# A change to a kernel

A Trainium2 kernel in Tile. Each change is traced through the code before it is run; then its result is given, and at the end why.

## The inputs

The reference program's inputs, by name, type and shape:

~~~text
x: float32 [6250, 128]
src: int32 [100000]
dst: int32 [100000]
edge_attr_128: float32 [100000, 128]
edge_attr_16: float32 [100000, 16]
edge_weight: float32 [100000]
L0_gnn_Wm1: float32 [306, 128]
L0_gnn_bm1: float32 [128]
L0_gnn_Wm2: float32 [128, 128]
L0_gnn_bm2: float32 [128]
L0_gnn_Wm3: float32 [128, 128]
L0_gnn_bm3: float32 [128]
L0_gnn_Wu1: float32 [256, 128]
L0_gnn_bu1: float32 [128]
L0_gnn_Wu2: float32 [128, 128]
L0_gnn_bu2: float32 [128]
L0_gnn_Wi1: float32 [128, 128]
L0_gnn_bi1: float32 [128]
L0_gnn_Wi2: float32 [128, 128]
L0_gnn_bi2: float32 [128]
L1_gnn_att_w: float32 [1, 384]
L1_gnn_att_b: float32 [1]
~~~

## The kernel

This version passes the check below. Parts that the changes do not touch are left out, as marked.

~~~python
from contextlib import ExitStack
import concourse.bass as bass
import concourse.tile as tile
from concourse import mybir
from concourse.masks import make_identity
from concourse._compat import with_exitstack
F32 = mybir.dt.float32
I32 = mybir.dt.int32
AF = mybir.ActivationFunctionType
OP = mybir.AluOpType
AX = mybir.AxisListType
PSUM = bass.MemoryType.PSUM
DRAM = bass.MemoryType.DRAM
P = 128
# ... lines 15 to 49 left out
):
    nc = tc.nc
    N, F = x.shape
    E = src.shape[0]
    NB = (N + P - 1) // P
    NFULL = N // P
    NREM = N - NFULL * P
    CE = 8
    GE = P * CE
    NGF = E // GE
    TAIL = E - NGF * GE
    TP, TCE = 112, 6
    assert F == P and TAIL == TP * TCE and 0 < NREM < P
    NG = NGF + 1
    GROUPS = [(g * GE, P, CE) for g in range(NGF)] + [(NGF * GE, TP, TCE)]
# ... lines 65 to 70 left out
    dram = ctx.enter_context(tc.tile_pool(name="dram", bufs=1, space=DRAM))
# ... lines 72 to 76 left out
    row_lo = dram.tile([2, E], F32, name="row_lo")
    const = ctx.enter_context(tc.tile_pool(name="const", bufs=1))
# ... lines 79 to 82 left out
    part = const.tile([P, 1], F32, name="part")
    nc.gpsimd.iota(part, pattern=[[0, 1]], base=0, channel_multiplier=1,
                   allow_small_or_imprecise_dtypes=True)
    dump = const.tile([P, 1], F32, name="dump")
    nc.vector.tensor_scalar(dump, part, float(N), None, op0=OP.add)
    noff = const.tile([KR, 1], F32, name="noff")
    nc.vector.tensor_scalar(noff, part[:KR], -STEP, None, op0=OP.mult)
# ... lines 90 to 92 left out
    before = const.tile([P, P], F32, name="before")
    nc.vector.tensor_scalar(before, cols, part, None, op0=OP.is_lt)
# ... lines 95 to 140 left out
    with tc.tile_pool(name="init", bufs=1) as init, \
            tc.tile_pool(name="initw", bufs=3) as initw, \
            tc.tile_pool(name="initp", bufs=2, space=PSUM) as initp:
        nc.vector.memset(idc, 0)
        for s, v in enumerate((src, dst)):
            nc.sync.dma_start(idc[:, s, :NGF], v[:NGF * GE].rearrange("(g p c) -> p g c", p=P, c=CE))
            nc.sync.dma_start(idc[:TP, s, NGF, :TCE], v[NGF * GE:].rearrange("(p c) -> p c", c=TCE))
# ... lines 148 to 151 left out
        RP = 80
        raw = init.tile([RP, 2, E // RP], I32, name="raw")
        for s, v in enumerate((src, dst)):
            nc.sync.dma_start(raw[:, s], v.rearrange("(p c) -> p c", p=RP))
        rawlo = init.tile([RP, 2, E // RP], I32, name="rawlo")
        nc.vector.tensor_single_scalar(rawlo, raw, P - 1, OP.bitwise_and)
        for t, r in ((raw, row_id), (rawlo, row_lo)):
# ... lines 159 to 163 left out
        nc.vector.tensor_single_scalar(part_i, idc, 7, OP.arith_shift_right)
        nc.vector.tensor_copy(hif, part_i)
        lo_i = init.tile([P, NG, CE], I32, name="lo_i")
        nc.vector.tensor_single_scalar(lo_i, idc[:, 0], P - 1, OP.bitwise_and)
# ... lines 168 to 175 left out
        for b0 in range(0, NB, 4):
            nb = min(4, NB - b0)
            pt = initp.tile([F, 4, P], F32, name="pt")
            for i in range(nb):
                nc.tensor.transpose(pt[:, i], x_sb[:, b0 + i], ident)
            nc.vector.tensor_copy(xT[:, b0:b0 + nb], pt[:, :nb])
# ... lines 182 to 189 left out
    with tc.tile_pool(name="eload", bufs=2) as eload, \
            tc.tile_pool(name="egat", bufs=3) as egat, \
            tc.tile_pool(name="ework", bufs=2) as ework, \
            tc.tile_pool(name="eout", bufs=6) as eout, \
            tc.tile_pool(name="ep1", bufs=2, space=PSUM) as ep1, \
            tc.tile_pool(name="ep2", bufs=2, space=PSUM) as ep2, \
            tc.tile_pool(name="ep3", bufs=3, space=PSUM) as ep3:
        state = {}
        def fetch(g):
# ... lines 199 to 204 left out
            ids = eload.tile([P, 2, GE], F32, name="ids")
            nc.sync.dma_start(ids[:n, :, :ne], row_id[:, e0:e0 + ne].partition_broadcast(n))
            dist = eload.tile([KR, GE], F32, name="dist")
            nc.sync.dma_start(dist[:, :ne], edge_weight[e0:e0 + ne].partition_broadcast(KR))
# ... lines 209 to 215 left out
            same = ework.tile([P, 2, CE, P], F32, name="same")
            col = idf[:n, :, g, :C]
            nc.vector.tensor_tensor(
                same[:n, :, :C, :n], ids[:n, :, :ne].rearrange("p s (j c) -> p s c j", c=C),
                col[:, :, :, None].to_broadcast([n, 2, C, n]), op=OP.is_equal)
            earlier = ework.tile([P, 2, CE, P], F32, name="earlier", bufs=1)
# ... lines 222 to 227 left out
            nc.vector.tensor_scalar(to[:n, :, :C], col, -1.0, dump[:n], op0=OP.mult, op1=OP.add)
# ... lines 229 to 236 left out
        def messages(g):
            e0, n, C = GROUPS[g]
            vals, ga, gb, same, rows, rbf = state.pop(g)
# ... lines 240 to 242 left out
            nc.vector.tensor_reduce(ew3[:n, g, :C], prod[:n, :C], AX.X, OP.add)
# ... lines 244 to 261 left out
            for c in range(C):
# ... lines 263 to 267 left out
                sums = eout.tile([P, RW + F], F32, name="sums")
# ... lines 269 to 272 left out
                for s, tabs, part_ in ((1, t_dst, sums[:n, :RW]), (0, t_src, sums[:n, RW:])):
                    t = tabs[c % 2]
                    nc.gpsimd.indirect_dma_start(
                        out=t[:, :],
                        out_offset=bass.IndirectOffsetOnAxis(ap=rows[:n, s, c:c + 1], axis=0),
                        in_=part_, in_offset=None, compute_op=OP.add)
# ... lines 279 to 289 left out
    stat = ctx.enter_context(tc.tile_pool(name="stat", bufs=1))
    def layernorm(t, tag):
        for b in range(NB):
            st = stat.tile([P, 6], F32, name="st", bufs=4)
            nc.vector.bn_stats(st, t[:, b])
            nc.vector.bn_aggr(mv[:, b], st)
        rstd = stat.tile([P, NB], F32, name="rstd")
        nc.scalar.activation(rstd, mv[:, :, 1], AF.Sqrt, bias=eps)
        nc.vector.reciprocal(rstd, rstd)
        for b in range(NB):
            nc.vector.tensor_scalar(t[:, b], t[:, b], mv[:, b, 0:1], rstd[:, b:b + 1],
                                    op0=OP.subtract, op1=OP.mult)
    CB = 7
    assert NB % CB == 0
    with tc.tile_pool(name="nload", bufs=2) as nload, \
            tc.tile_pool(name="nwork", bufs=2) as nwork, \
            tc.tile_pool(name="np", bufs=1, space=PSUM) as npp:
        for b0 in range(0, NB, 4):
            nb = min(4, NB - b0)
            rs = slice(b0 * P, (b0 + nb) * P)
# ... lines 310 to 314 left out
            rc = nwork.tile([P, 4], F32, name="rc")
# ... lines 316 to 319 left out
            pt = npp.tile([F, 4, P], F32, name="pt", bufs=2)
            pc = npp.tile([1, 4, P], F32, name="pc")
            for i in range(nb):
                nc.tensor.transpose(pt[:, i], agg[:, i, :F], ident)
                nc.tensor.matmul(pc[:, i], lhsT=agg[:, i, 2 * F:], rhs=ident, start=True, stop=True)
            aT = nwork.tile([F, 4, P], F32, name="aT")
            nc.scalar.copy(aT[:, :nb], pt[:, :nb])
            cT = nwork.tile([1, 4, P], F32, name="cT")
# ... lines 328 to 331 left out
            oT = nwork.tile([F, 4, P], F32, name="oT")
# ... lines 333 to 336 left out
            u1 = nwork.tile([F, 4, P], F32, name="u1")
# ... lines 338 to 340 left out
            u2 = nwork.tile([F, 4, P], F32, name="u2")
            nc.vector.tensor_scalar(u2[:, :nb], pv[:, :nb], bu2c, None, op0=OP.add)
            pw = npp.tile([F, 4, P], F32, name="pw")
            nc.tensor.matmul(pw[:, :nb], lhsT=wi1, rhs=u2[:, :nb], start=True, stop=True)
            u3 = nwork.tile([F, 4, P], F32, name="u3")
            nc.scalar.activation(u3[:, :nb], pw[:, :nb], AF.Silu, bias=bi1c)
            py = npp.tile([P, 4, F], F32, name="py")
# ... lines 348 to 353 left out
        n2 = stat.tile([P, NB], F32, name="n2")
        for b0 in range(0, NB, CB):
            xb = x1[:, b0:b0 + CB]
            for other, to in ((xb, n2), (attw[:, 0:1].to_broadcast([P, CB, F]), a_t[:, 0]),
                              (attw[:, 1:2].to_broadcast([P, CB, F]), a_t[:, 1])):
                sq = nwork.tile([P, CB, F], F32, name="sq")
                nc.vector.tensor_mul(sq, xb, other)
                nc.vector.tensor_reduce(to[:, b0:b0 + CB], sq, AX.X, OP.add)
        pn = stat.tile([P, NB], F32, name="pn")
        nc.scalar.activation(pn, n2, AF.Sqrt)
        nc.vector.tensor_scalar(pn, pn, MIN_NORM, None, op0=OP.max)
        y = stat.tile([P, NB], F32, name="y")
        nc.vector.tensor_scalar(y, pn, CLIP, None, op0=OP.min)
        lp = stat.tile([P, NB], F32, name="lp")
        lm = stat.tile([P, NB], F32, name="lm")
# ... lines 369 to 371 left out
        nc.vector.tensor_scalar(lp, lp, 0.5, None, op0=OP.mult)
        y2 = stat.tile([P, NB], F32, name="y2")
        se = stat.tile([P, NB], F32, name="se")
        nc.vector.tensor_mul(y2, y, y)
        nc.vector.tensor_scalar(se, y2, 1.0 / 7, 1.0 / 5, op0=OP.mult, op1=OP.add)
        nc.vector.tensor_mul(se, se, y2)
        nc.vector.tensor_scalar(se, se, 1.0 / 3, None, op0=OP.add)
        nc.vector.tensor_mul(se, se, y2)
        nc.vector.tensor_scalar(se, se, 1.0, None, op0=OP.add)
        nc.vector.tensor_mul(se, se, y)
        near = stat.tile([P, NB], F32, name="near")
# ... lines 383 to 390 left out
    with tc.tile_pool(name="aload", bufs=2) as aload, \
            tc.tile_pool(name="awork", bufs=2) as awork, \
            tc.tile_pool(name="ap1", bufs=3, space=PSUM) as ap1, \
            tc.tile_pool(name="ap2", bufs=1, space=PSUM) as ap2:
        pS = ap2.tile([P, 2, NB], F32, name="pS")
        for g, (e0, n, C) in enumerate(GROUPS):
            ne = n * C
            los = aload.tile([P, 2, GE], F32, name="los")
            nc.sync.dma_start(los[:, :, :ne], row_lo[:, e0:e0 + ne].partition_broadcast(P))
            ohT = awork.tile([P, 2, CE, P], F32, name="ohT")
            nc.vector.tensor_scalar(ohT[:, :, :C, :n],
                                    los[:, :, :ne].rearrange("p s (j c) -> p s c j", c=C),
                                    part, None, op0=OP.is_equal)
            hot = awork.tile([P, CE, 3, NB], F32, name="hot")
            for s in range(2):
                nc.vector.tensor_tensor(
                    hot[:n, :C, 1 - s], cols[:n, None, :NB].to_broadcast([n, C, NB]),
                    hif[:n, s, g, :C, None].to_broadcast([n, C, NB]), op=OP.is_equal)
            lo = awork.tile([P, CE, P], F32, name="lo")
            nc.vector.tensor_tensor(
                lo[:n, :C], cols[:n, None, :].to_broadcast([n, C, P]),
                lof[:n, g, :C, None].to_broadcast([n, C, P]), op=OP.is_equal)
            pg = ap1.tile([P, CE, 2, 64], F32, name="pg")
            for c in range(C):
                for s in range(2):
                    nc.tensor.matmul(pg[:n, c, 1 - s, :NB], lhsT=ohT[:, s, c, :n], rhs=a_t[:, s],
                                     start=True, stop=True)
            pick = awork.tile([P, CE, 2, NB], F32, name="pick")
            nc.vector.tensor_mul(pick[:n, :C], pg[:n, :C, :, :NB], hot[:n, :C, 0:2])
            lg = awork.tile([P, CE], F32, name="lg")
            nc.vector.tensor_reduce(lg[:n, :C], pick[:n, :C].rearrange("p c s b -> p c (s b)"),
                                    AX.X, OP.add)
# ... lines 423 to 426 left out
            for c in range(C):
                nc.tensor.matmul(pS, lhsT=lo[:n, c], rhs=hot[:n, c, 1:3],
                                 start=(g == 0 and c == 0), stop=(g == NG - 1 and c == C - 1))
        nc.vector.tensor_copy(att_sum, pS)
    with tc.tile_pool(name="fload", bufs=3) as fload, tc.tile_pool(name="fwork", bufs=2) as fwork:
        rc = stat.tile([P, NB], F32, name="rc")
        nc.vector.tensor_scalar(rc, att_sum[:, 0], 1.0, None, op0=OP.max)
        nc.vector.reciprocal(rc, rc)
        f1 = stat.tile([P, NB], F32, name="f1")
        nc.vector.tensor_scalar(f1, att_sum[:, 1], 1.0, None, op0=OP.add)
        nc.vector.tensor_mul(f1, f1, s_log)
        n2 = stat.tile([P, NB], F32, name="n2b")
        for b0 in range(0, NB, CB):
            sl = slice(b0, b0 + CB)
# ... lines 441 to 452 left out
            nc.vector.tensor_reduce(n2[:, sl], sq, AX.X, OP.add)
        nrm = stat.tile([P, NB], F32, name="nrm")
        nc.scalar.activation(nrm, n2, AF.Sqrt)
        un = stat.tile([P, NB], F32, name="un")
        nc.vector.tensor_scalar(un, nrm, MIN_NORM, None, op0=OP.max)
        fac = stat.tile([P, NB], F32, name="fac")
# ... lines 459 to 461 left out
        xn = stat.tile([P, NB], F32, name="xn")
# ... lines 463 to 465 left out
        nc.vector.tensor_scalar(xn, xn, MAXNORM, None, op0=OP.mult)
        nc.vector.tensor_mul(fac, fac, xn)
        for b0 in range(0, NB, CB):
            sl = slice(b0, b0 + CB)
# ... lines 470 to 474 left out
W = 64
WE = 256
# ... lines 477 to 479 left out
def early(g, half):
    if left(g) == EARLY[g % 3][half]:
        return None
    return EARLY[g % 3][half]
# ... lines 484 to 513 left out
):
    nc = tc.nc
    with tc.tile_pool(name="verdict", bufs=1) as verdict:
# ... lines 517 to 525 left out
def window_path(ctx, tc, bad, x, src, dst, edge_attr, edge_weight, Wm1, bm1, Wm2, bm2, Wm3, bm3,
# ... lines 527 to 531 left out
    E = src.shape[0]
    NB = (N + P - 1) // P
# ... lines 534 to 539 left out
    GE = 4 * WE
    NG = (E + GE - 1) // GE
    NWIN = (E + WE - 1) // WE
    LAST = E - (NWIN - 1) * WE
    TAIL = E - (NG - 1) * GE
    assert F == P and 0 < NREM < P and LAST % 2 == 0 and LAST < WE and WE - LAST <= E
    assert N + GE - TAIL + (NG * 4 - NWIN) * 0 > 0 and N + WE - LAST <= ROWS and NG <= P
# ... lines 547 to 549 left out
    dram = ctx.enter_context(tc.tile_pool(name="dram", bufs=1, space=DRAM))
# ... lines 551 to 558 left out
    def stretch(g):
        return sum(g >= lo for lo, _, _ in GENS) - 1
    def table_of(g, b):
        return early_of[stretch(g) > 0][b + g % 2 * 3] if b < 3 else lates_of[stretch(g)][b - 3 + g % 2 * 5]
    row_lo = dram.tile([NG, 2, GE], BF16, name="row_lo")
    row_rel = dram.tile([NG, GE], BF16, name="row_rel")
    const = ctx.enter_context(tc.tile_pool(name="const", bufs=1))
    ident = const.tile([P, P], F32, name="ident")
    make_identity(nc, ident)
    part = const.tile([P, 1], F32, name="part")
    nc.gpsimd.iota(part, pattern=[[0, 1]], base=0, channel_multiplier=1,
                   allow_small_or_imprecise_dtypes=True)
    caps = const.tile([P, len(GENS), 8], F32, name="caps")
    dumps = const.tile([P, len(GENS), 2, 8], F32, name="dumps")
    nc.vector.memset(caps[:, 0, :3], float(LO))
    nc.vector.memset(caps[:, 1:, :3], float(FIRST[0]))
    for j, (_, cap, _) in enumerate(GENS):
        nc.vector.memset(caps[:, j, 3:], float(cap))
        for b0, n, lo in ((0, 3, LOW + NB * HI if j else NB * LO), (3, 5, NB * cap)):
            nc.gpsimd.iota(dumps[:, j, :, b0:b0 + n], pattern=[[n * P, 2], [P, n]], base=lo,
                           channel_multiplier=1, allow_small_or_imprecise_dtypes=True)
    cols = const.tile([P, P], F32, name="cols")
    nc.gpsimd.iota(cols, pattern=[[1, P]], base=0, channel_multiplier=0,
                   allow_small_or_imprecise_dtypes=True)
    cols_b = const.tile([P, P], BF16, name="cols_b")
    nc.vector.tensor_copy(cols_b, cols)
    beside = ctx.enter_context(tc.tile_pool(name="beside", bufs=1, space=PSUM)).tile([P, 4, P], F32, name="beside")
    nc.vector.tensor_copy(beside[:, 0], cols)
    cols_p = beside[:, 0]
    ones = const.tile([1, P], F32, name="ones")
    nc.vector.memset(ones, 1.0)
    ones_b = const.tile([P, P], BF16, name="ones_b")
    nc.vector.memset(ones_b, 1.0)
    tri = const.tile([P, P], BF16, name="tri")
    nc.vector.tensor_scalar(tri, cols, part, None, op0=OP.is_gt)
    upto = const.tile([P, P], BF16, name="upto")
# ... lines 595 to 600 stand in the diff
    def later(t, w):
        waiting.append(lambda: nc.gpsimd.dma_start(t, w))
    def weight(w, name):
        t = const.tile([P, F], F32, name=name)
        later(t, w)
        return t
    def column(b, name):
        t = const.tile([F, 1], F32, name=name)
        later(t, b[:, None])
        return t
    def row(b, name):
        t = const.tile([1, F], F32, name=name)
        later(t, b[None, :])
        return t
    wm1n = const.tile([P, 2, F], F32, name="wm1n")
    nc.scalar.dma_start(wm1n, Wm1[:2 * F].rearrange("(s k) f -> k s f", s=2))
    until = ExitStack()
    sent = until.enter_context(tc.tile_pool(name="sent", bufs=1, side="right"))
    NL = 12
    lws = [sent.tile([P, F], F32, name=f"lw{i}") for i in range(NL)]
    nc.vector.memset(lws[0], 0.0)
    later(lws[0][KR:KR + RADIAL], Wm1[2 * F:])
    wm2 = weight(Wm2, "wm2")
    bm1c = column(bm1, "bm1c")
    bm2x = const.tile([P, F], F32, name="bm2x")
    later(bm2x, bm2[None, :].to_broadcast([P, F]))
# ... lines 627 to 629 left out
    nc.vector.tensor_scalar(third, part.to_broadcast([P, P]), 3.0, None, op0=OP.is_lt)
# ... lines 631 to 678 left out
    def fills(t, cap, lo):
# ... lines 680 to 683 left out
        for r in range(lo, cap, 32):
# ... lines 685 to 702 left out
    def bias_rows(pool, bx, bp):
        b3 = split3(pool, bx, [P, F], "bs")
        sum3, pick3 = (pool.tile([P, F], F32, name=n) for n in ("sum3", "pick3"))
        for i in range(3):
            is_i = pool.tile([P, 1], F32, name="is_i")
            nc.vector.tensor_scalar(is_i, part, float(i), None, op0=OP.is_equal)
            nc.vector.tensor_scalar(pick3 if i else sum3, b3[i], is_i, None, op0=OP.mult)
# ... lines 710 to 716 left out
    def extent(g):
        nk = windows(g)
        ne = min(GE, E - g * GE)
        return nk, ne // WE, ne
    def load(g):
        nk, nf, ne = extent(g)
        e0 = g * GE
        near = eload.tile([P, GE], F32, name="near")
        near_d = near[:KR].bitcast(BF16)[:, :GE]
        if nf < nk:
            nc.vector.memset(near[KR:], 0.0)
        nc.sync.dma_start(near_d, row_rel[g].partition_broadcast(KR))
        nc.sync.dma_start(near[KR:, :ne], edge_weight[e0:e0 + ne].partition_broadcast(KR))
        ids[g] = near
    def load_attr(g):
        nk, nf, ne = extent(g)
        e0 = g * GE
# ... lines 734 to 747 left out
    with tc.tile_pool(name="init", bufs=1) as init, \
            tc.tile_pool(name="initw", bufs=3) as initw, \
            tc.tile_pool(name="initp", bufs=2, space=PSUM) as initp:
# ... lines 751 to 755 left out
        raw = init.tile([NG, 2, GE], I32, name="raw")
        R0 = 96
        assert R0 == NG - 2 and NG * GE - E < GE
        nc.gpsimd.iota(raw[R0:, 0, TAIL:], pattern=[[1, GE - TAIL]], base=N, channel_multiplier=0)
        nc.vector.memset(raw[R0:, 1, TAIL:], -1)
        for lo, hi in ((0, 8), (8, 24), (24, NB)):
            nc.sync.dma_start(xs[:112, lo:hi], xv[:112, lo:hi])
            nc.sync.dma_start(xs[112:P - 1, lo:hi], xv[112:, lo:hi])
            nc.sync.dma_start(xs[P - 1:, lo:min(hi, XL)],
                              x[(P - 1) * NB + lo:(P - 1) * NB + min(hi, XL)][None])
        for s, v in enumerate((src, dst)):
            nc.scalar.dma_start(raw[:R0, s], v[:R0 * GE].rearrange("(g e) -> g e", e=GE))
            nc.scalar.dma_start(raw[R0:NG - 1, s], v[None, R0 * GE:(NG - 1) * GE])
            nc.scalar.dma_start(raw[NG - 1:, s, :TAIL], v[None, (NG - 1) * GE:])
# ... lines 770 to 776 left out
        rawf = init.tile([NG, 2, GE], F32, name="rawf")
# ... lines 778 to 802 left out
        def least():
            nc.vector.tensor_scalar(gone, dw, 0.0, 1e6, op0=OP.is_lt, op1=OP.mult)
            nc.vector.tensor_add(gone, gone, dw)
        def bases():
            nc.vector.tensor_sub(mx, mx, base)
            nc.vector.tensor_scalar(base, base, 0.0, float(ROWS - W), op0=OP.max, op1=OP.min)
            nc.vector.tensor_reduce(wide, mx, AX.X, OP.max)
            nc.vector.tensor_scalar(badc[:NG], wide, float(W), None, op0=OP.is_ge)
# ... lines 811 to 823 left out
        def upper(s):
            nc.vector.tensor_single_scalar(ti, (src_i, dst_i)[s], 7, OP.arith_shift_right)
            nc.vector.tensor_copy(hif[:, s], ti)
        def rest():
            nc.vector.tensor_single_scalar(ti, src_i, P - 1, OP.bitwise_and)
            nc.vector.tensor_copy(lof, ti)
            nc.vector.tensor_scalar(behind, hif[:, 0, :, NG - 1], float(NB), 1e4,
                                    op0=OP.is_ge, op1=OP.mult)
            nc.vector.tensor_add(hif[:, 0, :, NG - 1], hif[:, 0, :, NG - 1], behind)
        def begins():
            for b0, b1, lo, hi_, cap in [(0, 3, 0, NG, LO)] + [
                    (3, 8, GENS[j][0], GENS[j + 1][0] if j + 1 < len(GENS) else NG, GENS[j][1])
                    for j in range(len(GENS))]:
                nc.vector.tensor_scalar(first[:, b0:b1, lo:hi_], hif[:, 0, b0:b1, lo:hi_], float(cap),
                                        None, op0=OP.mult)
        def copy_lws():
            for lw in lws[1:]:
                nc.vector.tensor_copy(lw, lws[0])
        def lower(s):
            rb = init.tile([NG, 4, 2, P], BF16, name="rb", bufs=2)
            nc.scalar.copy(rb, raw[:, s].rearrange("g (k p c) -> g k c p", k=4, c=2))
            nc.scalar.dma_start(row_lo[:, s], rb.rearrange("g k c p -> g (k c p)"))
        pieces = [
            lambda: nc.vector.tensor_copy(rawf[:, 0], raw[:, 0]),
            lambda: turn(0),
            lambda: nc.vector.tensor_copy(rawf[:, 1], raw[:, 1]),
            lambda: nc.vector.tensor_reduce(mx, dw, AX.X, OP.max),
            least,
            lambda: nc.vector.tensor_reduce(base, gone, AX.X, OP.min),
            bases, spread, relative, lambda: turn(1), lambda: upper(0), lambda: upper(1), rest, begins,
# ... lines 854 to 860 stand in the diff
            if r < len(rounds):
                b0, nb = rounds[r]
                pt = initp.tile([F, 4, P], F32, name="pt")
                for i in range(nb):
                    nc.tensor.transpose(pt[:, i], xs[:, b0 + i], ident)
                nc.scalar.copy(xT[:, b0:b0 + nb], pt[:, :nb])
        clear_sums = [lambda i=i, lo=lo: nc.scalar.copy(
            acc[:, i, lo:lo + 800].rearrange("p (a b) -> p a b", a=2),
            zrow[:, None, :400].to_broadcast([P, 2, 400])) for i in (0, 2) for lo in range(0, ROWS, 800)]
        turn_x(0)
        for s in range(2):
            if s:
                load(0)
                load_attr(0)
                load(1)
            for r, (b0, nb) in enumerate(rounds):
                if s == 0:
                    turn_x(r + 1)
                if r % 2 == 0:
                    pj_sb = initw.tile([P, 8, F], F32, name="pj_sb")
                pj = initp.tile([P, 4, F], F32, name="pj")
                for i in range(nb):
                    nc.tensor.matmul(pj[:, i], lhsT=xT[:, b0 + i], rhs=wm1n[:, s],
                                     start=True, stop=True)
                at = b0 % 8
                if s == 0:
                    nc.vector.tensor_copy(pj_sb[:, at:at + nb], pj[:, :nb])
                else:
                    nc.scalar.copy(pj_sb[:, at:at + nb], pj[:, :nb])
                    if r < 8:
                        clear_sums.pop(0)()
                if r % 2 or r == len(rounds) - 1:
                    lo = b0 - at
                    nc.sync.dma_start(tabs[s][:, lo:lo + at + nb], pj_sb[:, :at + nb])
                if s or r >= 3:
                    for _ in range(1):
                        if pieces:
                            pieces.pop(0)()
# ... lines 899 to 902 left out
    with tc.tile_pool(name="ework", bufs=2, reuse_waits="tile") as ework, \
            tc.tile_pool(name="ep1", bufs=2, reuse_waits="tile", space=PSUM) as ep1, \
            tc.tile_pool(name="ep2", bufs=2, reuse_waits="tile", space=PSUM) as ep2, \
            tc.tile_pool(name="ep3", bufs=2, reuse_waits="tile", space=PSUM) as ep3, \
            tc.tile_pool(name="eslot", bufs=1, reuse_waits="tile", space=PSUM) as eslot:
        gas, feats, hots, hid1, hid2, sums, his = ({} for _ in range(7))
# ... lines 909 to 915 left out
        def load_rows(g):
            _, at = nc.values_load_multi_w_load_instructions(
                base_i[0:1, g, :windows(g)], engines=(ET.SP,), min_val=0, max_val=ROWS - W,
                skip_runtime_bounds_check_because="clamped")
            for k in range(windows(g)):
                nc.sync.dma_start(lws[(4 * g + k) % NL][:W], p_dst[bass.ds(at[k], W)])
# ... lines 922 to 931 left out
        def prepare(g, half):
            nk = windows(g)
            near = ids[g]
            if half == 0:
                hi = ework.tile([P, 8, NB], BF16, name="hi")
                nc.vector.tensor_tensor(hi, cols_p[:, None, :NB].to_broadcast([P, 8, NB]),
                                        hif[:, 0, :, g, None].to_broadcast([P, 8, NB]),
                                        op=OP.is_equal)
# ... lines 940 to 949 left out
            nd = near[:KR].bitcast(BF16)[:, :GE].rearrange("p (k c j) -> p k c j", k=4, c=2)
            k0, k1 = 2 * half, min(2 * half + 2, nk)
            nc.vector.tensor_scalar(feat[:KR, k0:k1], nd[:, k0:k1], part[:KR], None, op0=OP.is_equal)
            if half == 0:
# ... lines 954 to 962 left out
        def place(g):
            j = stretch(g)
            prod = ework.tile([P, 8, NB], F32, name="prods", bufs=1)
            hi = his.pop(g)
# ... lines 967 to 972 left out
            nc.vector.tensor_reduce(slot, prod, AX.X, OP.add)
            over = ework.tile([P, 8], F32, name="over")
            part2 = ework.tile([P, 3], F32, name="part2")
            nc.vector.tensor_tensor(over, slot, caps[:, j], op=OP.is_ge)
            if j:
                nc.vector.tensor_scalar(part2, hif[:, 0, :3, g], float(HI - LO), float(LOW - LO),
                                        op0=OP.mult, op1=OP.add)
                nc.vector.scalar_tensor_tensor(part2, slot[:, :3], float(LO), part2,
                                               op0=OP.is_ge, op1=OP.mult)
# ... lines 982 to 984 left out
            nc.vector.scalar_tensor_tensor(slot, over, 1e6, slot, op0=OP.mult, op1=OP.add)
            nc.vector.tensor_tensor(to_i[:, :, g], slot, dumps[:, j, g % 2], op=OP.min)
            if g + 1 == GENS[1][0]:
                most = ework.tile([P, 1], F32, name="most")
                nc.vector.tensor_reduce(most, counts[:, 0], AX.X, OP.max)
                nc.vector.tensor_scalar(most, most, float(LO), None, op0=OP.is_gt)
                nc.vector.tensor_tensor(badc, badc, most, op=OP.max)
            for q, (end, cap, lo) in enumerate((
                    (NG,) + FIRST, (GENS[j + 1][0] if j + 1 < len(GENS) else NG,) + GENS[j][1:])):
                if g + 1 == end:
                    most = ework.tile([P, 1], F32, name="most")
                    nc.vector.tensor_reduce(most, counts[:, q], AX.X, OP.max)
                    nc.vector.tensor_scalar(most, most, float(cap), None, op0=OP.is_gt)
                    nc.vector.tensor_tensor(badc, badc, most, op=OP.max)
                    nc.vector.tensor_reduce(most, counts[:, q, :NB - 1], AX.X, OP.min)
                    nc.vector.tensor_scalar(most, most, float(lo), None, op0=OP.is_lt)
                    nc.vector.tensor_tensor(badc, badc, most, op=OP.max)
                    nc.vector.memset(counts[:, q], 0.0)
        def hot_of(g):
            nk = windows(g)
            hot = ework.tile([P, 8, W], F32, name="hot")
            nc.vector.tensor_tensor(
                hot[:, :2 * nk], cols_p[:, None, :W].to_broadcast([P, 2 * nk, W]),
                rel[:, :2 * nk, g, None].to_broadcast([P, 2 * nk, W]), op=OP.is_equal)
            hot_b = ework.tile([P, 4, W], BF16, name="hot_b")
            nc.vector.tensor_add(hot_b[:, :nk], hot[:, :2 * nk:2], hot[:, 1:2 * nk:2])
            hots[g] = hot, hot_b
        def weigh(g):
# ... lines 1013 to 1017 left out
            nc.vector.tensor_reduce(ew3[:, :n, g], prod[:, :n], AX.X, OP.add)
# ... lines 1019 to 1034 left out
        def layer2(i):
# ... lines 1036 to 1039 left out
            h1 = hid1.pop(i)
# ... lines 1041 to 1046 left out
        def sum_up(i):
# ... lines 1048 to 1050 left out
            h2 = hid2.pop(i)
            hot, hot_b = hots[g]
            head, rest = attrs[g]
            ps = ep3.tile([P, 2, 3, W], F32, name="ps")
# ... lines 1055 to 1064 left out
        def add_up(i):
# ... lines 1066 to 1068 left out
            ps = sums.pop(i)
            for k in range(kk):
                at = nc.values_load(base_i[0:1, g, k0 + k:k0 + k + 1], engines=(ET.DVE,), min_val=0,
                                    max_val=ROWS - W, skip_runtime_bounds_check_because="clamped")
                nc.vector.tensor_add(acc[:, :, bass.ds(at, W)], acc[:, :, bass.ds(at, W)], ps[:, k])
# ... lines 1074 to 1076 left out
        def turn():
            pt = ep1.tile([F, 4, P], F32, name="pa")
            for q, w in enumerate((wm3, wu2)):
                nc.tensor.transpose(pt[:, q], w, ident)
            nc.vector.tensor_copy(turned, pt[:, :2])
        def multiply():
            pt = ep1.tile([F, 4, P], F32, name="pa")
            for q, w in enumerate((wu1b, wi1)):
                nc.tensor.matmul(pt[:, q], lhsT=turned[:, q], rhs=w, start=True, stop=True)
            nc.tensor.matmul(pt[:1, 2], lhsT=bm3c, rhs=wu1b, start=True, stop=True)
            nc.tensor.matmul(pt[:, 3, :1], lhsT=wi1, rhs=bu2c, start=True, stop=True)
            for q, t in enumerate((w3u, w2i)):
                nc.vector.tensor_copy(t, pt[:, q])
            nc.vector.tensor_copy(b3u, pt[:1, 2])
            nc.vector.tensor_add(b2i, pt[:, 3, :1], bi1c)
            nc.vector.tensor_reduce(wsum, attw[:, :2], AX.X, OP.add)
# ... lines 1093 to 1102 left out
        for g in range(NG + 2):
            for half in range(2):
                i = 2 * g + half
                if half == 0 and g + 2 < NG:
                    load_rows(g + 2)
                if half == 0 and g + 2 < NG:
                    load(g + 2)
                if half == 0 and g + 1 < NG:
                    load_attr(g + 1)
                if clear and i % 4 == 0:
                    nc.sync.dma_start(*clear.pop(0))
                gather(g + 2, range(4 * half, 4 * half + 4))
                if g < NG and early(g, half) is not None:
                    scatter(g, early(g, half), attrs[g][0][:, early(g, half)])
# ... lines 1117 to 1124 left out
                if g < NG and half == 0:
                    hot_of(g)
                if g + 1 < NG:
                    prepare(g + 1, half)
                    if half:
                        place(g + 1)
                if g < NG and half == 1:
                    weigh(g)
                sum_up(i - 2)
                if g + 1 < NG and half == 0:
                    rank(g + 1)
                if g + 1 < NG and half == 1:
# ... lines 1137 to 1148 left out
    def move_middle():
# ... lines 1150 to 1155 left out
        for i, (g, b) in enumerate(bs):
            k, c = divmod(b, 2)
            e0 = g * GE + k * WE
            assert e0 + WE <= E
            nc.sync.dma_start(t[:, i, :F], edge_attr[e0:e0 + WE].rearrange("(p c) f -> p c f", c=2)[:, c])
        at = [b * NG + g for g, b in bs]
        if len(bs) == 3 and at[1] - at[0] == at[2] - at[1] > 0:
            nc.scalar.copy(t[:, :3, F + 2], lof.rearrange("p b g -> p (b g)")[:, at[0]:at[2] + 1:at[1] - at[0]])
        else:
            for i, (g, b) in enumerate(bs):
                nc.scalar.copy(t[:, i, F + 2:F + 3], lof[:, b, g:g + 1])
        for i, (g, b) in enumerate(bs):
            scatter(g, b, t[:, i])
    aload = ctx.enter_context(tc.tile_pool(name="aload", bufs=4, reuse_waits="tile"))
    node = ctx.enter_context(tc.tile_pool(name="node", bufs=1, reuse_waits="tile"))
    x1 = node.tile([P, NB, F], F32, name="x1")
    sup = acc[:, 1].rearrange("p (b f) -> p b f", f=F)
    mv = node.tile([P, NB, 2], F32, name="mv")
    dots = node.tile([P, 2, NB], F32, name="dots")
    s_log = node.tile([P, NB], F32, name="s_log")
    rstd = node.tile([P, NB], F32, name="rstd")
    shift = node.tile([P, NB], F32, name="shift")
    stat = ctx.enter_context(tc.tile_pool(name="stat", bufs=1, reuse_waits="tile"))
    w3 = stat.tile([P, 4 * NG, 3], BF16, name="w3")
    hi_t = [stat.tile([P, 8, NB + 3], BF16, name=f"hi{i}") for i in range(3)]
    for t in hi_t:
        nc.vector.memset(t[:, :, NB:], 1.0)
# ... lines 1183 to 1191 stand in the diff
        NW = 4 * NG
        base_f = nwork.tile([P, NW], F32, name="bits", bufs=1)[:1]
        nc.vector.tensor_copy(base_f.rearrange("o (k g) -> o k g", g=NG), base_i.rearrange("o g k -> o k g"))
        pw_ = npp.tile([F, 4, P], F32, name="pu")
        pbx = pw_.rearrange("p a b -> p (a b)")[:, :NW]
        nc.tensor.matmul(pbx, lhsT=ones, rhs=base_f, start=True, stop=True)
        base_w = nwork.tile([P, NW], I32, name="base_w", bufs=1)
        nc.vector.tensor_copy(base_w, pbx)
# ... lines 1200 to 1213 stand in the diff
            xn = nwork.tile([P, 4, F], F32, name="xn", bufs=3)
            full = min(b0 + nb, NFULL) - b0
            if b0 + nb > NFULL:
                nc.vector.memset(xn[:, full:nb], 0.0)
                nc.sync.dma_start(xn[:NREM, full], x[NFULL * P:])
            if full:
                nc.sync.dma_start(xn[:, :full], x[b0 * P:(b0 + full) * P].rearrange(
                    "(b p) f -> p b f", p=P))
            for _ in range(3):
                move_middle()
            if b0 == 24:
                for g in range(3):
                    load_lo(g)
            px = npp.tile([F, 4, P], F32, name="px")
            pm = npp.tile([P, 4, P], F32, name="pm")
            pn_ = npp.tile([P, 4], F32, name="pn")
            for i in range(nb):
                bl = slice((b0 + i) * P, (b0 + i + 1) * P)
                nc.tensor.transpose(px[:, i], xn[:, i], ident)
                nc.tensor.transpose(pm[:, i], acc[:, 1, bl], ident)
                nc.tensor.matmul(pn_[:, i:i + 1], lhsT=acc[:1, 2, bl], rhs=ones[:, :1],
                                 start=True, stop=True)
            xT = nwork.tile([F, 4, P], F32, name="xT")
            nc.scalar.copy(xT[:, :nb], px[:, :nb])
            rc = nwork.tile([P, 4], F32, name="rc")
# ... lines 1239 to 1246 left out
            u1 = nwork.tile([F, 4, P], F32, name="u1")
# ... lines 1248 to 1250 left out
            u3 = nwork.tile([F, 4, P], F32, name="u3")
            nc.scalar.activation(u3[:, :nb], pw[:, :nb], AF.Silu, bias=b2i)
            py = npp.tile([P, 4, F], F32, name="py", bufs=2)
# ... lines 1254 to 1257 left out
            for b in range(b0, b0 + nb):
                st = nwork.tile([P, 6], F32, name="st", bufs=4)
                nc.vector.bn_stats(st, x1[:, b])
                nc.vector.bn_aggr(mv[:, b], st)
            for s in range(2):
                sq = nwork.tile([P, 4, F], F32, name="sq", bufs=1)
                nc.vector.tensor_mul(sq[:, :nb], x1[:, b0:b0 + nb],
                                     beside[:, 1 + s:2 + s].to_broadcast([P, nb, F]))
                nc.vector.tensor_reduce(dots[:, s, b0:b0 + nb], sq[:, :nb], AX.X, OP.add)
# ... lines 1267 to 1270 left out
        nc.vector.scalar_tensor_tensor(shift, mv[:, :, 0], -1.0, rstd, op0=OP.mult, op1=OP.mult)
        a_t = stat.tile([P, 2, NB], F32, name="a_t")
        for s in range(2):
            nc.vector.tensor_mul(a_t[:, s], dots[:, s], rstd)
            nc.vector.scalar_tensor_tensor(a_t[:, s], shift, wsum[:, s:s + 1], a_t[:, s],
                                           op0=OP.mult, op1=OP.add)
        pn = stat.tile([P, NB], F32, name="pn")
        nc.vector.tensor_mul(pn, mv[:, :, 1], rstd)
        nc.vector.tensor_mul(pn, pn, rstd)
        nc.scalar.activation(pn, pn, AF.Sqrt, scale=float(F))
        nc.vector.tensor_scalar(pn, pn, MIN_NORM, None, op0=OP.max)
        y = stat.tile([P, NB], F32, name="y")
        nc.vector.tensor_scalar(y, pn, CLIP, None, op0=OP.min)
        lp = stat.tile([P, NB], F32, name="lp")
        lm = stat.tile([P, NB], F32, name="lm")
        nc.scalar.activation(lp, y, AF.Ln, bias=1.0, scale=1.0)
        nc.scalar.activation(lm, y, AF.Ln, bias=1.0, scale=-1.0)
        nc.vector.tensor_sub(lp, lp, lm)
        nc.vector.tensor_scalar(lp, lp, 0.5, None, op0=OP.mult)
        y2 = stat.tile([P, NB], F32, name="y2")
        se = stat.tile([P, NB], F32, name="se")
        nc.vector.tensor_mul(y2, y, y)
        nc.vector.tensor_scalar(se, y2, 1.0 / 7, 1.0 / 5, op0=OP.mult, op1=OP.add)
        nc.vector.tensor_mul(se, se, y2)
        nc.vector.tensor_scalar(se, se, 1.0 / 3, None, op0=OP.add)
        nc.vector.tensor_mul(se, se, y2)
        nc.vector.tensor_scalar(se, se, 1.0, None, op0=OP.add)
        nc.vector.tensor_mul(se, se, y)
        near = stat.tile([P, NB], F32, name="near")
        nc.vector.tensor_scalar(near, y, 0.05, None, op0=OP.is_lt)
        nc.vector.tensor_sub(se, se, lp)
        nc.vector.tensor_mul(se, se, near)
        nc.vector.tensor_add(lp, lp, se)
        nc.vector.reciprocal(pn, pn)
        nc.vector.tensor_mul(s_log, lp, pn)
# ... lines 1306 to 1318 stand in the diff
        nc.vector.tensor_mul(w_b, w_b, second)
        nc.vector.tensor_add(w_a, w_a, w_b)
        for q in range(3):
            nc.vector.tensor_copy(w3[:, :, q], w_a)
            if q < 2:
                nc.vector.tensor_sub(w_a, w_a, w3[:, :, q])
    S = F + 2
    NE = LATE[0]
    att_sum = node.tile([P, NB], F32, name="att_sum")
    sums_ = acc[:, 0, :NB * S].rearrange("p (b f) -> p b f", f=S)
    AT = [(first_t, FIRST[0])] + [(t, g[1]) for t, g in zip(lates, GENS)]
    BR = 12
    def plan():
        left = [list(range(NB)) for _ in GENS]
        since = [0] + [g[0] + 3 for g in GENS[1:]] + [NG]
        todo = {}
        for it in range(NG + 1):
            there = [i for i in range(len(GENS)) if since[i] <= it]
            pace = sum(len(left[i]) * AT[i][1] // P for i in there) / max(1, since[len(there)] - it)
            rows = 0
            us = todo[it] = []
            for i in there:
                c = AT[i][1] // P
                while left[i] and rows < pace and rows + c <= BR:
                    h = left[i].pop(0)
                    rows += c
                    if us and us[-1][0] == i and us[-1][2] < 2:
                        us[-1][2] += 1
                    else:
                        us.append([i, h, 1])
        assert not any(left)
        return todo
    todo = plan()
    with tc.tile_pool(name="bwork", bufs=2, reuse_waits="tile") as bwork, \
            tc.tile_pool(name="bp", bufs=3, reuse_waits="tile", space=PSUM) as bp:
# ... lines 1354 to 1371 left out
        def bucket_hot(us, bts):
            ohs = bwork.tile([P, BR, P], F32, name="oh")
            out_, at = [], 0
            for (i, h0, nh), bt in zip(us, bts):
# ... lines 1376 to 1378 left out
                nc.vector.tensor_tensor(
                    oh.rearrange("p h c e -> p (h c) e"), cols_p[:, None, :].to_broadcast([P, nh * c, P]),
                    bt.rearrange("p h c f -> p (h c) f")[:, :, F + 2, None].to_broadcast([P, nh * c, P]),
                    op=OP.is_equal)
# ... lines 1383 to 1403 left out
                    nc.vector.tensor_add(t, t, pb[:, :n])
        with tc.tile_pool(name="awork", bufs=2, reuse_waits="tile") as awork, \
                tc.tile_pool(name="ap1", bufs=3, reuse_waits="tile", space=PSUM) as ap1, \
                tc.tile_pool(name="ap2", bufs=1, reuse_waits="tile", space=PSUM) as ap2, \
                tc.manual_schedule():
            pS = ap2.tile([P, NB], F32, name="pS")
            rows_, hot, pgs, atts = ({} for _ in range(4))
            loaded, ohs = {}, {}
            def load_late(g):
                if g >= NG:
                    return
                n = 2 * windows(g)
                t = rows_[g] = a_rows[g % len(a_rows)]
                e0 = g * GE
                nc.sync.dma_start(t[:, 0, :F], edge_attr[e0 + WE:e0 + 2 * WE].rearrange(
                    "(p c) f -> p c f", c=2)[:, 1])
                nf = min(GE, E - e0) // WE
                for k in range(2, nf):
                    nc.sync.dma_start(t[:, 2 * k - NE:2 * k - NE + 2, :F],
                                      edge_attr[e0 + k * WE:e0 + (k + 1) * WE].rearrange(
                                          "(p c) f -> p c f", c=2))
                if nf < windows(g):
                    nc.vector.memset(t[:, 2 * nf - NE:2 * nf - NE + 2, :F], 0.0)
                    nc.sync.dma_start(t[:LP, 2 * nf - NE:2 * nf - NE + 2, :F],
                                      edge_attr[e0 + nf * WE:].rearrange("(p c) f -> p c f", c=2))
            def one_hots(g):
# ... lines 1430 to 1441 stand in the diff
                    return
                ohT = hot[g][0]
# ... lines 1444 to 1452 stand in the diff
                lg = awork.tile([P, 8], F32, name="lg")
                pick = awork.tile([P, 8, NB + 3], F32, name="pick")
                nc.vector.tensor_mul(pick[:, :n], pgs.pop(g)[:, :n], hot[g][1][:, :n])
                nc.vector.tensor_reduce(lg[:, :n], pick[:, :n], AX.X, OP.add)
                nc.vector.tensor_add(lg[:, :n], lg[:, :n], ew3[:, :n, g])
                nc.scalar.activation(rows_[g][:, :n - NE, F + 1], lg[:, NE:n], AF.Sigmoid, bias=attb)
                nc.scalar.copy(rows_[g][:, :n - NE, F + 2], lof[:, NE:n, g])
                atts[g] = awork.tile([P, NE], F32, name="att", bufs=3)
                nc.scalar.activation(atts[g], lg[:, :NE], AF.Sigmoid, bias=attb)
            def move(g):
                t = rows_.pop(g)
                for b in [b for b in (4, 6, 3, 5, 7) if b < 2 * windows(g)]:
                    scatter(g, b, t[:, b - NE])
            def weigh_one_hots(g):
                hi = hot.pop(g)[1]
                lo = awork.tile([P, NE, P], F32, name="lo")
                nc.vector.tensor_tensor(lo, cols_p[:, None, :].to_broadcast([P, NE, P]),
                                        lof[:, :NE, g, None].to_broadcast([P, NE, P]), op=OP.is_equal)
                at = awork.tile([P, NE, NB], F32, name="at")
                nc.vector.tensor_mul(at, hi[:, :NE, :NB],
                                     atts.pop(g)[:, :, None].to_broadcast([P, NE, NB]))
                return lo, at
            def sum_up(g, lo, at):
                for b in range(NE):
                    nc.tensor.matmul(pS, lhsT=lo[:, b], rhs=at[:, b],
# ... lines 1478 to 1486 left out
            for it in range(NG + 2):
# ... lines 1488 to 1495 left out
                pbs = bucket_mm(us, loaded.pop(it - 1, []), ohs.pop(it - 1, []))
# ... lines 1497 to 1507 left out
        with tc.tile_pool(name="fwork", bufs=2, reuse_waits="tile") as fwork, \
                tc.tile_pool(name="fp", bufs=1, reuse_waits="tile", space=PSUM) as fp:
# ... lines 1510 to 1519 left out
            nc.vector.scalar_tensor_tensor(q1, q1, float(F), rstd, op0=OP.mult, op1=OP.mult)
            def chunk(b0):
                sl = slice(b0, b0 + CB)
# ... lines 1523 to 1529 left out
                for b in range(CB):
                    nc.vector.scalar_tensor_tensor(sup[:, b0 + b], s7[:, b, :F], rc[:, b:b + 1],
                                                   sup[:, b0 + b], op0=OP.mult, op1=OP.add,
# ... lines 1533 to 1537 left out
                nc.vector.tensor_reduce(tx[:, sl], xp, AX.X, OP.add)
            def finish(b0, b1):
                sl = slice(b0, b1)
# ... lines 1541 to 1546 left out
                V.scalar_tensor_tensor(f, sums_[:, sl, F + 1], 1.0, att_sum[:, sl], op0=OP.add, op1=OP.add)
# ... lines 1548 to 1562 left out
                V.scalar_tensor_tensor(fac, xn_, MAXNORM, fac, op0=OP.mult, op1=OP.mult)
                V.scalar_tensor_tensor(m, ts[:, sl], 1.0 / F, fac, op0=OP.mult, op1=OP.mult)
                V.tensor_mul(va, fac, n2)
                V.scalar_tensor_tensor(va, h, 2.0, va, op0=OP.mult, op1=OP.add)
# ... lines 1567 to 1569 left out
                V.scalar_tensor_tensor(va, va, 1.0 / F, n2, op0=OP.mult, op1=OP.subtract)
# ... lines 1571 to 1573 left out
                V.scalar_tensor_tensor(h, h, 1.0, va, op0=OP.add, op1=OP.mult)
                V.scalar_tensor_tensor(m, m, -1.0, va, op0=OP.mult, op1=OP.mult)
                V.tensor_mul(fac, fac, va)
                for b in range(b0, b1):
                    c = slice(b - b0, b - b0 + 1)
                    nc.scalar.activation(x1[:, b], x1[:, b], AF.Identity, bias=m[:, c], scale=h[:, c])
                    V.scalar_tensor_tensor(x1[:, b], sup[:, b], fac[:, c], x1[:, b],
                                           op0=OP.mult, op1=OP.add)
# ... lines 1582 to 1616 left out
~~~

## The check

Each version is built for the chip and then run in the instruction-level simulator with its race detector on. The run must end, and the outputs must be finite and agree with the reference within bounds. A version can fail by a data race, a semaphore race, a deadlock, NaN or inf, wrong values, a read of memory that it has not written, or a refusal by the build. The simulator fills memory that was never written with NaN and refuses most reads of bytes that still belong to an earlier tile. Tile gives a tile its slot at its first write; tiles of one tag take their slots in the order in which the code first writes them, while other ready work may be reordered; a deadlock over slots is found when the kernel is built.

## Change 1, to the kernel above

~~~diff
--- before.py
+++ after.py
@@ -595,6 +595,12 @@
     nc.vector.tensor_scalar(upto, cols, part, None, op0=OP.is_le)
     eps = const.tile([P, 1], F32, name="eps")
     nc.vector.memset(eps, LN_EPS)
+    part64 = const.tile([P, 1], F32, name="part64")
+    nc.vector.tensor_scalar(part64, part, float(W), -float(W), op0=OP.is_ge, op1=OP.mult)
+    nc.vector.tensor_add(part64, part64, part)
+    twice = const.tile([P, 2], F32, name="twice")
+    for i in range(2):
+        nc.vector.tensor_scalar(twice[:, i:i + 1], part, 2.0, float(i), op0=OP.mult, op1=OP.add)
     noff = const.tile([P, 1], F32, name="noff")
     nc.vector.tensor_scalar(noff, part, -float(KR), -STEP, op0=OP.add, op1=OP.mult)
     waiting = []
@@ -854,7 +860,8 @@
             lambda: bias_rows(init, bm2x, bm2p),
             lambda: nc.vector.tensor_copy(beside[:, 1:], attw),
             copy_lws,
-            lambda: nc.vector.tensor_single_scalar(raw, raw, P - 1, OP.bitwise_and)]
+            lambda: [nc.vector.tensor_single_scalar(raw[:, i], raw[:, i], (P, W)[i] - 1, OP.bitwise_and)
+                     for i in range(2)]]
         tabs = [t[:NB * P].rearrange("(p r) f -> p r f", r=NB) for t in (p_src, p_dst)]
         rounds = [(b0, min(4, NB - b0)) for b0 in range(0, NB, 4)]
         def turn_x(r):
@@ -1183,9 +1190,11 @@
     los = {}
     def load_lo(g):
         if g < NG:
-            los[g] = aload.tile([P, 2, 8, P], BF16, name="los")
-            nc.sync.dma_start(los[g].rearrange("p s b e -> p (s b e)"),
-                              row_lo[g].rearrange("s e -> (s e)").partition_broadcast(P))
+            los[g] = aload.tile([P, 12, P], BF16, name="los")
+            nc.sync.dma_start(los[g][:, :8].rearrange("p b e -> p (b e)"), row_lo[g, 0].partition_broadcast(P))
+            for h in range(2):
+                nc.sync.dma_start(los[g][h * W:(h + 1) * W, 8:].rearrange("p b e -> p (b e)"),
+                                  row_lo[g, 1, h * GE // 2:(h + 1) * GE // 2].partition_broadcast(W))
     with tc.tile_pool(name="nwork", bufs=2, reuse_waits="tile") as nwork, \
             tc.tile_pool(name="np", bufs=1, reuse_waits="tile", space=PSUM) as npp, \
             tc.manual_schedule(engines={ET.SP, ET.Pool}):
@@ -1200,14 +1209,16 @@
         bits = nwork.tile([P, NW], I32, name="bits", bufs=1)
         bits_f = nwork.tile([P, NW], F32, name="bits_f", bufs=1)
         second = nwork.tile([P, NW], F32, name="second", bufs=1)
-        up = nwork.tile([P, 2, NW], F32, name="up", bufs=1)
-        nc.vector.tensor_single_scalar(bits, base_w, P - 1, OP.bitwise_and)
+        up = nwork.tile([P, 2, 2, NW], F32, name="up", bufs=1)
+        nc.vector.tensor_single_scalar(bits, base_w, W - 1, OP.bitwise_and)
         nc.vector.tensor_copy(bits_f, bits)
-        nc.vector.tensor_scalar(second, bits_f, part, None, op0=OP.is_gt)
-        nc.vector.tensor_single_scalar(bits, base_w, 7, OP.arith_shift_right)
+        nc.vector.tensor_scalar(second, bits_f, part64, None, op0=OP.is_gt)
+        nc.vector.tensor_single_scalar(bits, base_w, 6, OP.arith_shift_right)
         nc.vector.tensor_copy(bits_f, bits)
         for q in range(2):
-            nc.vector.tensor_scalar(up[:, q], bits_f, float(q), part, op0=OP.add, op1=OP.is_equal)
+            for i in range(2):
+                nc.vector.tensor_scalar(up[:, q, i], bits_f, float(q), twice[:, i:i + 1],
+                                        op0=OP.add, op1=OP.is_equal)
         for b0 in range(0, NB, 4):
             nb = min(4, NB - b0)
             sl = slice(b0 * P, (b0 + nb) * P)
@@ -1306,13 +1317,16 @@
         nc.vector.tensor_mul(a_t, a_t, s_log[:, None, :].to_broadcast([P, 2, NB]))
         pt = npp.tile([F, 4, P], F32, name="px")
         nc.tensor.transpose(pt[:NB, 0], a_t[:, 1], ident)
-        a_up = stat.tile([NB, P], F32, name="a_up")
-        nc.vector.tensor_copy(a_up, pt[:NB, 0])
+        a_up = stat.tile([NB, 2, 2, W], F32, name="a_up")
+        nc.vector.tensor_copy(a_up, pt[:NB, 0].rearrange("h (i l) -> h i l", l=W)[:, :, None].to_broadcast(
+            [NB, 2, 2, W]))
         a3 = split3(node, a_t[:, 0], [P, NB], "a3")
         two = [npp.tile([P, 4, P], F32, name=n).rearrange("p a b -> p (a b)")[:, :NW]
                for n in ("pm", "pw")]
         for q, t in enumerate(two):
-            nc.tensor.matmul(t, lhsT=a_up, rhs=up[:NB, q], start=True, stop=True)
+            for i in range(2):
+                nc.tensor.matmul(t, lhsT=a_up[:, i].rearrange("h s l -> h (s l)"), rhs=up[:NB, q, i],
+                                 start=i == 0, stop=i == 1)
         w_a, w_b = (nwork.tile([P, NW], F32, name=n, bufs=1) for n in ("bits", "base_w"))
         nc.vector.tensor_copy(w_a, two[0])
         nc.vector.tensor_sub(w_b, two[1], w_a)
@@ -1430,12 +1444,14 @@
                 if g >= NG:
                     return
                 n = 2 * windows(g)
-                ohT = awork.tile([P, 2, 8, P], BF16, name="ohT")
-                nc.vector.tensor_scalar(ohT, los.pop(g), part, None, op0=OP.is_equal)
+                ohT = awork.tile([P, 12, P], BF16, name="ohT")
+                lo = los.pop(g)
+                nc.vector.tensor_scalar(ohT[:, :8], lo[:, :8], part, None, op0=OP.is_equal)
                 hi = hi_t[g % 3]
                 nc.vector.tensor_tensor(
                     hi[:, :n, :NB], cols_p[:, None, :NB].to_broadcast([P, n, NB]),
                     hif[:, 0, :n, g, None].to_broadcast([P, n, NB]), op=OP.is_equal)
+                nc.vector.tensor_scalar(ohT[:, 8:], lo[:, 8:], part64, None, op0=OP.is_equal)
                 hot[g] = ohT, hi
             def look_up(g):
                 if g >= NG:
@@ -1444,9 +1460,10 @@
                 pg = pgs[g] = ap1.tile([P, 8, NB + 3], F32, name="pg")
                 for b in range(2 * windows(g)):
                     for q in range(3):
-                        nc.tensor.matmul(pg[:, b, :NB], lhsT=ohT[:, 0, b], rhs=a3[q],
+                        nc.tensor.matmul(pg[:, b, :NB], lhsT=ohT[:, b], rhs=a3[q],
                                          start=q == 0, stop=q == 2)
-                    nc.tensor.matmul(pg[:, b, NB:], lhsT=ohT[:, 1, b], rhs=w3[:, b // 2 * NG + g],
+                    half = slice(b // 4 * W, b // 4 * W + W)
+                    nc.tensor.matmul(pg[:, b, NB:], lhsT=ohT[half, 8 + b % 4], rhs=w3[half, b // 2 * NG + g],
                                      start=True, stop=True)
             def logits(g):
                 n = 2 * windows(g)
~~~

### Trace

1. Hunks, in order.
- 595: new `const` tiles `part64` [128,1] and `twice` [128,2].
- 854: the `raw` mask splits: src `& 127`, dst `& 63`.
- 1183: `los` shrinks to [128,12,128] bf16 in `aload`; one DMA becomes three.
- 1200: `up` grows to [128,2,2,NW] in `nwork`; mask 63, shift 6, `part64` and `twice` as pointer scalars.
- 1306: `a_up` becomes [NB,2,2,64]; PSUM tags `pm`, `pw` each take a two-matmul group.
- 1430: `ohT` [128,12,128], written by two DVE instructions.
- 1444: the last matmul into `pg` (pool `ap1`, bufs=3) contracts over 64 partitions, from 0 or from 64.

2. Constants. `assert R0 == NG - 2` with `R0 = 96` gives NG = 98, NW = 392, GE = 1024. NB is `(N + P - 1) // P`, which is 49 for the 6250 rows of x. `ROWS - W` clamps and `acc[:, 0, :NB * S]` do not fix ROWS. The clears cover `range(0, ROWS, 800)` for two planes, and `r < 8` pops eight, which leaves ROWS open. The first path asserts `NB % 7 == 0`, and the loads use `(24, NB)`, so NB is at least 28 if CB is 7 there too.

3. `part64`. For p = 63: (63 >= 64) = 0, times -64, plus 63 gives 63. For p = 64: -64 + 64 = 0. For p = 127: 63. So it is p mod 64. `twice[p, i]` = 2p + i. Both read `part`, written by the `iota` above, and both are written whole before any read.

4. Mask. Is it applied before `lower(s)` copies `raw` into `row_lo`? It keeps the same place as the last entry of `pieces`; the calls to `lower` are left out. Pad dst -1 becomes 63, exact in bf16 and inside 0..63. `raw[:, i]` starts at partition 0, in place, int32.

5. `load_lo`. `lower` orders each row as `(k c p)`, so block b = 2k + c is elements 128b..128b+127. `h * GE // 2` gives 0:512 for h = 0 and 512:1024 for h = 1. Partitions 0..63, slots 8..11 take dst blocks 0..3; partitions 64..127 take blocks 4..7. The first DMA fills slots 0..7 on 128 partitions. All 128 × 12 × 128 elements are named once, so nothing unwritten is read by `lo[:, 8:]`.

6. Window table. With base = 64B + r, `second[p]` = (r > p mod 64), and `up[h, q, i]` = (B + q == 2h + i). `a_up[h, i, s, l]` = `pt[h, 64i + l]`, repeated over s; the source is one PSUM input with a zero step. The matmul has K = NB, M = 128, N = 392, which is 1568 B, inside one bank. Summed over i: `two[q][64s + l, w]` = a[64(B + q) + l]. Test base = 200 (B = 3, r = 8), dst = 260: l = 4 < 8, so q = 1, B + q = 4, h = 2, i = 0, node 256 + 4 = 260. Test dst = 203: l = 11, q = 0, h = 1, i = 1, node 128 + 64 + 11 = 203. Both match, given dst - base < W, which `is_ge float(W)` in `bases` flags otherwise.

7. Flags there. `start=i == 0` clears the bank bits, i = 1 adds. `pm` and `pw` are separate live tiles, so q = 1 does not clear the group of q = 0. Both matmuls use rows from partition 0.

8. Space. `up` grows 3136 B to 6272 B; `a_up` 512 B to 1024 B; `los` drops 1024 B × 4 bufs; `part64` and `twice` add little. During `nwork` the net is a drop of roughly 400 B. `ohT` drops 1024 B × 2.

9. `one_hots`. `ohT[:, 8:]` compares values 0..63 with `part64`, all operands from partition 0. Its DVE neighbours write `hi` and `ohT[:, :8]`, disjoint bytes. Both parts exist before `look_up`.

10. `look_up` indices. b = 0: half 0:64, slot 8, column g. b = 3: 0:64, slot 11, column 98 + g. b = 4: 64:128, slot 8, column 196 + g. b = 7: slot 11, column 294 + g. These agree with step 5, and `w3` holds the same table in both halves by step 6. `lhsT` and `rhs` start on the same partition, 0 or 64, which the Trainium skill's TensorE page lists as legal tile positions. Values are right.

11. Row tiles in `pg`. The Trainium skill's PSUM page states that different row tiles may not write one bank at the same time, that software must synchronise them, and that writes from different row tiles of one tiling mode into one bank and quadrant collide. Tile gives two TensorE instructions queue order only. The K = 64 matmuls write all 128 output partitions, so all four quadrants. Row tile (0) serves b = 0..3 and row tile (64) serves b = 4..7, of one tile `pg`. Do they share a bank? Each b spans (NB + 3) × 4 B. Block 4 starts at 16(NB + 3) B, and a bank edge falls exactly there only for NB = 125. `pg[:n, c, 1 - s, :NB]` in a 64-wide slot of the first path bounds NB at 64. With eight clears for ROWS = 3200 or sixteen for 6400, NB = 49 fits (6272 rows): 52 × 4 × 8 = 1664 B, one bank. For any NB up to 61 the whole tile is one bank, and NB = 63 still puts b = 3 and b = 4 in bank 0 (b = 4 ends at 1320 B). So both row tiles write one bank.

12. What lies between them? PE order: b = 3 `pg[:, 3, NB:]` on rows 0..63; three K = 128 matmuls into `pg[:, 4, :NB]`; then `pg[:, 4, NB:]` on rows 64..127. No semaphore is written, and all inputs (`ohT`, `a3`, `w3`) are ready before the loop, so no data wait falls there. The same page says matmuls start and complete in program order, but by the TensorE page matmuls on different row groups may overlap. The full-array matmuls share rows with both tiles, which may in practice separate the two K = 64 writes; the Trainium skill does not say that a full-array matmul acts as a fence. Each (64) write also sits beside K = 128 writes of another tile shape in that bank. No printed line orders these pairs by completion. This arises at g = 0, whose 8 blocks reach b = 4.

13. Bits in `pg`. The `start=True` at `pg[:, b, NB:]` clears bits only after the group of q = 0..2 has ended; data of earlier blocks stays, and the next group opens with `start`.

14. Weighing. Steps 3 to 10 and 13 close on values, coverage and space. The one open point is steps 11 and 12: writes from row tiles 0 and 64 into the single bank of `pg` with queue order only, the stated exception to Tile's bank safety. The intervening full-array matmuls share PE rows with each K = 64 matmul, so every adjacent pair overlaps in rows and the two disjoint tiles are never neighbours; three accumulating matmuls that need the whole array stand between them, and matmuls complete in order. That makes a conflict possible rather than certain. The riskiest new access is `pg[:, 4, NB:]` from `ohT[64:128, 8]`, and the line that separates it is the `q` loop `nc.tensor.matmul(pg[:, b, :NB], lhsT=ohT[:, b], rhs=a3[q], ...)`. The version is expected to pass, with a PSUM bank conflict as the main risk.

Verdict before the run: it passes the check (chance of passing: 60 in 100).

### Result

The version failed with a data race.

~~~text
PsumBankConflict: PSUM bank conflict (core 0): PE WRITE(pg_17929) and the earlier PE WRITE(pg_17929) both use PSUM bank 4, partitions 0-31, and nothing orders them: the earlier instruction is PE instruction #5376 and engine PE is only synchronized with PE instructions through #5344. PSUM collision: two Tensor Engine matmuls from different row tiles (stationary operands at SBUF partitions 0 and 64, tiling mode 64x128) write the same PSUM bank quadrant (partitions 0-127 and 0-127) without ordering. The PE array runs different row tiles of one tiling mode concurrently; on trn2 this is NRT error 1004 (PSUM_COLLISION) at 4 or more fp32 columns per matmul and silently wrong sums at 1-2 columns.
Prior Instruction I-17945 :  PE Matmult out=[dt.float32@pg_17929_set+205:[[416, 128], [1, 3]]] in=[dt.bfloat16@w3_16517_set+294:[[1176, 64], [1, 3]], dt.bfloat16@ohT_17925_set+1408:[[1536, 64], [1, 128]]] start_tensor_calc=True stop_tensor_calc=True tile_size=(64, 128) tile_position=(0, 0) ldweights=False 
Current Instruction I-17949 :  PE Matmult out=[dt.float32@pg_17929_set+257:[[416, 128], [1, 3]]] in=[dt.bfloat16@w3_16517_set+75852:[[1176, 64], [1, 3]], dt.bfloat16@ohT_17925_set+99328:[[1536, 64], [1, 128]]] start_tensor_calc=True stop_tensor_calc=True tile_size=(64, 128) tile_position=(64, 0) ldweights=False 
~~~

## Trying a fix

Step 11 found it: I-17945 and I-17949 are `pg[:, 3, NB:]` and `pg[:, 4, NB:]`, row tiles 0 and 64, in bank 4. The repair must remove the row tiles; 128-row contractions suffice once each window's unused half of `w_a`, hence `w3`, is zero.

~~~diff
--- before.py
+++ after.py
@@ -1333,4 +1333,6 @@
         nc.vector.tensor_mul(w_b, w_b, second)
         nc.vector.tensor_add(w_a, w_a, w_b)
+        nc.vector.memset(w_a[W:, :2 * NG], 0.0)
+        nc.vector.memset(w_a[:W, 2 * NG:], 0.0)
         for q in range(3):
             nc.vector.tensor_copy(w3[:, :, q], w_a)
@@ -1463,6 +1465,5 @@
                         nc.tensor.matmul(pg[:, b, :NB], lhsT=ohT[:, b], rhs=a3[q],
                                          start=q == 0, stop=q == 2)
-                    half = slice(b // 4 * W, b // 4 * W + W)
-                    nc.tensor.matmul(pg[:, b, NB:], lhsT=ohT[half, 8 + b % 4], rhs=w3[half, b // 2 * NG + g],
+                    nc.tensor.matmul(pg[:, b, NB:], lhsT=ohT[:, 8 + b % 4], rhs=w3[:, b // 2 * NG + g],
                                      start=True, stop=True)
             def logits(g):
~~~

Every matmul into `pg` now spans 128 rows, so no row tile differs. Windows 0 and 1 fill columns 0..195 and keep rows 0..63; windows 2 and 3 keep rows 64..127. The other half adds one-hot values times zero, and `ohT[:, 8:]` is written whole. No tile grows and no PSUM bank is added. The remaining risk is a value error past the first group, which the failed run never reached. Chance of passing: 90 in 100.

The patched version passed the check.

The pass confirms that the check finds no row-tile pair and that the values agree; the patched version was not run on a chip. The patch cures the fault: `pg` receives only full-array matmuls, and the twelve slots stay. It gives up the 64-row contraction. "The repair must remove the row tiles" is too strong: separate banks, or a completion wait between the two tiles, would also supply what is missing.

## Why change 1 failed

The message and the PSUM page cited in step 11 give the rule: writes from different row tiles of one tiling mode into one bank and quadrant need synchronisation, and queue order does not count. Before the change, the matmuls into `pg` all used 128 rows, so the rule never applied there.

Chip harm is unclear (not run): the page measures error 1004 at 4 or more columns and wrong sums at 1-2, and these writes have 3.

The trace in hindsight. Steps 11 and 12 found the pair and noted "No printed line orders these pairs by completion". Step 14 then discounted it: "the line that separates it is the `q` loop". It let the full-array matmuls between the two writes stand in for synchronisation and took in-order completion on PE as protection, while row tiles in one bank are the stated exception to Tile's bank safety. The printed code showed one `pg` tile, `half` switching at b = 4, and no dependency forcing a wait, the same on every schedule; that sufficed to predict the failure.

The counts of step 11 hold: a bank edge at 16(NB + 3) = 2048 needs NB = 125, and 1320 B is where b = 4 ends in the case NB = 63 that the step states; with the NB = 49 that the message bears out it ends at 1040 B, in the same bank.

To carry over. When a change slices matmul operands to start partitions that make different row tiles of one tiling mode (here 0 and 64), check whether their outputs land in one PSUM bank and quadrant. If they do, look for a real wait between them; full-array matmuls issued in between are not counted as ordering by the check.
